# A change to a kernel

A Trainium2 kernel in raw Bass. Each change is traced through the code before it is run; then its result is given, and at the end why.

## The inputs

From the reference program:

~~~python
kernel_name = 'mk_cond_seq_d2_seqx_r2_dc1fb7'
~~~

The reference program's inputs, by name, type and shape:

~~~text
x: float32 [8, 512, 512]
condB_vol: float32 [8]
itok_B_34_63: int32 [8]
fside_Bx16xSxS_0: float32 [8, 16, 512, 512]
mask_Bx1xSxS_bk0: bool [8, 1, 512, 512]
L0_cond_w1: float32 [512, 2048]
L0_cond_b1: float32 [2048]
L0_cond_w2: float32 [2048, 512]
L0_cond_b2: float32 [512]
L0_cond_pd_w: float32 [512, 4]
L0_cond_pd_b: float32 [4]
L0_cond_vqc_w: float32 [2, 4, 3]
L0_cond_pu_w: float32 [4, 512]
L0_cond_pu_b: float32 [512]
L0_cond_q_scale: float32 [1]
L0_cond_ln_g: float32 [512]
L0_cond_ln_b: float32 [512]
L1_cond_W_ada: float32 [512, 1024]
L1_cond_b_ada: float32 [1024]
L1_cond_Wq: float32 [512, 512]
L1_cond_bq: float32 [512]
L1_cond_Wk: float32 [512, 512]
L1_cond_bk: float32 [512]
L1_cond_Wv: float32 [512, 512]
L1_cond_bv: float32 [512]
L1_cond_Wo: float32 [512, 512]
L1_cond_bo: float32 [512]
L1_cond_W1: float32 [512, 2048]
L1_cond_b1: float32 [2048]
L1_cond_W2: float32 [2048, 512]
L1_cond_b2: float32 [512]
L1_cond_g2: float32 [512]
L1_cond_beta2: float32 [512]
~~~

## The kernel

This version passes the check below. Parts that the changes do not touch are left out, as marked.

~~~python
from contextlib import ExitStack
import numpy as np
import concourse.bass as bass
from concourse import mybir
F32 = mybir.dt.float32
F32R = mybir.dt.float32r
BF16 = mybir.dt.bfloat16
U8 = mybir.dt.uint8
I32 = mybir.dt.int32
ALU = mybir.AluOpType
ACT = mybir.ActivationFunctionType
AX = mybir.AxisListType
P = 128
B, S, D, F, H = 8, 512, 512, 2048, 16
HD = D // H
KT = D // P
TT = S // P
FT = F // P
WIRES, LAYERS = 4, 2
DIM = 2 ** WIRES
# ... lines 21 to 55 left out
class Setup:
    LOADS = 9
    def __init__(self, nc, ctx, keep, t, consts, scratch, banks, w_pass, ada_row, ampt, prob):
        sb = lambda n, s, d=F32: ctx.enter_context(nc.sbuf_tensor(f"su_{n}", s, d))
        sem = lambda n: ctx.enter_context(nc.semaphore(f"su_{n}"))
        NV = LAYERS * WIRES * DIM + 4
        self.nc, self.keep, self.t, self.consts, self.scratch = nc, keep, t, consts, scratch
# ... lines 63 to 80 left out
    def load_ident(self, sp):
        sp.dma_start(self.keep.ident[:, :], self.consts["ident"]).then_inc(self.ident_in, 16)
# ... lines 83 to 106 left out
    def reduce_angle(self, link, ang, off, turns):
# ... lines 108 to 111 left out
        link(nc.vector.tensor_scalar(turns, turns, ROUND, None, ALU.subtract))
# ... lines 113 to 116 left out
    def choices(self, dve, link):
        nc, keep = self.nc, self.keep
        dve.wait_ge(self.s_in, 16 * self.LOADS)
        link(nc.vector.tensor_scalar(keep.take_q[:, :], self.vol[:, :], 0.5, None, ALU.is_gt))
        link(nc.vector.tensor_scalar(keep.take_f[:, :], keep.take_q[:, :], -1.0, 1.0, ALU.mult, ALU.add))
        link(nc.vector.scalar_tensor_tensor(self.qs[:, :], self.qs[:, :], -1.0, self.qs[:, :], ALU.mult, ALU.max))
        link(nc.vector.tensor_scalar(keep.q_factor[:, :], keep.take_q[:, :], self.qs[:, 0:1], None, ALU.mult))
# ... lines 124 to 157 left out
    def circuit_out(self, dve, link):
        nc, keep, part = self.nc, self.keep, self.part
# ... lines 160 to 165 left out
        for column, phase, op in ((0, cos_b, ALU.subtract), (1, sin_b, ALU.add)):
            nc.vector.scalar_tensor_tensor(keep.circuit[:, column * DIM:(column + 1) * DIM], re, phase, part[:, column, :],
                                           ALU.mult, op).then_inc(self.circuit_set, 1)
        nc.vector.tensor_copy(keep.zpu[:, :], self.banks[0][0:2 * DIM, :]).then_inc(self.circuit_set, 1)
    def ada_out(self, dve, link, half):
# ... lines 171 to 173 left out
        bank = self.banks[1 - half][0:B, :]
        if half == 0:
            link(nc.vector.tensor_tensor(ada[:, 0, :], bank, ada[:, 0, :], ALU.add))
            nc.vector.tensor_scalar(ada[:, 0, :], ada[:, 0, :], 1.0, None, ALU.add).then_inc(self.ada_rows, 1)
        else:
            nc.vector.tensor_tensor(ada[:, 1, :], bank, ada[:, 1, :], ALU.add).then_inc(self.ada_rows, 1)
# ... lines 180 to 194 left out
    def ada_product(self, pe, half):
        pe.wait_ge(self.silu, 1)
        pe.wait_ge(self.wada_in, 16 * half + 16)
        for k in range(KT):
            mm = self.nc.tensor.matmul(self.banks[1 - half][0:B, :], self.sig[:, k, :], self.wada[:, k, :],
                                       start=k == 0, stop=k == KT - 1)
        mm.then_inc(self.ada_mm, 1)
# ... lines 202 to 208 left out
def ffn_stage(nc, keep, t, table, scratch, l0, out):
# ... lines 210 to 214 left out
    with ExitStack() as ctx:
        sb = lambda n, s, d=F32: ctx.enter_context(nc.sbuf_tensor(f"{L}_{n}", s, d))
        ps = lambda n: ctx.enter_context(nc.psum_tensor(f"{L}_{n}", [P, 512], F32))
        sem = lambda n: ctx.enter_context(nc.semaphore(f"{L}_{n}"))
        w1h, w1l = sb("w1h", [P, KT, F], F32R), sb("w1l", [P, KT, F], F32R)
        w2h, w2l = sb("w2h", [P, FT, D], F32R), sb("w2l", [P, FT, D], F32R)
        xin = sb("xin", [P, TT, D])
        xres = sb("xres", [P, TT, D])
        w_pass = sb("w_pass", [P, TT, D])
        xth, xtl = sb("xth", [P, KT, S], F32R), sb("xtl", [P, KT, S], F32R)
# ... lines 225 to 232 left out
        turn = [ps(f"turn{i}") for i in range(2)]
# ... lines 234 to 237 left out
        turned, xt_hi, xt_lo = map(sem, ("turned", "xt_hi", "xt_lo"))
# ... lines 239 to 242 left out
        if l0:
# ... lines 244 to 257 left out
            setup = Setup(nc, ctx, keep, t, table, scratch, misc, w_pass, ada_row, ampt, prob)
# ... lines 259 to 279 left out
        def _(sp):
            if l0:
                setup.load_ident(sp)
            sp.dma_start(xin[:, :, :], rows(x_src[0])).then_inc(x_in, 16)
# ... lines 284 to 295 left out
            def body(b, first, last):
                if not last:
                    sp.wait_ge(turned, b * KT + KT)
                    sp.dma_start(xin[:, :, :], rows(x_src[b + 1])).then_inc(x_in, 16)
# ... lines 300 to 325 left out
        def _(pool):
# ... lines 327 to 344 left out
            def body(b, first, last):
# ... lines 346 to 353 left out
                if not l0 and not last:
                    norm(xin, b + 1, gain[:, :], offset[:, :])
# ... lines 356 to 362 left out
        def _(act):
            def split_weights(c):
                act.wait_ge(w_in[c % 2], 16 * (c // 2 + 1))
                nc.scalar.activation(chunks[c][1], passing[c % 2][:, :, :], ACT.Copy).then_inc(w_hi, 1)
# ... lines 367 to 371 left out
            def turn_out(b):
                for k in range(KT):
                    act.wait_ge(turned, b * KT + k + 1)
                    nc.scalar.activation(xth[:, k, :], turn[k % 2][:, :], ACT.Copy).then_inc(xt_hi, 1)
            def body(b, first, last):
                if l0:
                    act.wait_ge(p_mm, b + 1)
                    nc.scalar.activation(pt[:, :], misc[0][0:2 * WIRES, :], ACT.Copy).then_inc(pt_out, 1)
                for m in range(FT):
# ... lines 381 to 383 left out
                    nc.scalar.activation(hid[m % 2][:, :], turn[m % 2][:, :], func, bias=b1c[:, m:m + 1]).then_inc(h_act, 1)
# ... lines 385 to 400 left out
                    if l0 and m == 10:
                        act.wait_ge(amp_turned, b + 1)
                        nc.scalar.activation(ampt[:, :], misc[0][0:DIM, :], ACT.Copy).then_inc(ampt_out, 1)
# ... lines 404 to 406 left out
                    if not l0 and not last and m == 6:
                        norm(xin, b + 1)
                if not last:
# ... lines 410 to 415 left out
        def _(dve):
# ... lines 417 to 419 left out
            if l0:
# ... lines 421 to 423 left out
                nc.vector.tensor_tensor(pd[:, :, WIRES:2 * WIRES], pdw[:, :, :], pd[:, :, 0:WIRES].bitcast(F32),
                                        ALU.subtract).then_inc(pd_set, 1)
            def split_weights(c):
                _, hi, lo = chunks[c]
                dve.wait_ge(w_hi, c + 1)
                nc.vector.tensor_tensor(lo, passing[c % 2][:, :, :], hi.bitcast(F32), ALU.subtract).then_inc(w_lo, 1)
# ... lines 430 to 441 left out
            def norm_alone(buf, n, g, o, written):
                norm_stats(buf, n)
                for i in range(TT):
                    link.step(nc.vector.scalar_tensor_tensor(buf[:, i, :], buf[:, i, :], mv[:, i, 0:1], g,
                                                             ALU.subtract, ALU.mult))
# ... lines 447 to 453 left out
            def turn_out(b):
                for k in range(KT):
                    dve.wait_ge(xt_hi, b * KT + k + 1)
                    nc.vector.tensor_tensor(xtl[:, k, :], turn[k % 2][:, :], xth[:, k, :].bitcast(F32), ALU.subtract)\
                        .then_inc(xt_lo, 1)
            def circuit_row(b, first):
                if not first:
                    dve.wait_ge(row_added, b * TT)
                link(nc.vector.tensor_scalar(row[:, :], b2r[:, :], keep.take_f[:, bass.ds(b, 1)], None, ALU.mult))
                nc.vector.scalar_tensor_tensor(row[:, :], pub_row[:, :], keep.q_factor[:, bass.ds(b, 1)], row[:, :],
# ... lines 464 to 488 left out
            def circuit_add(b, i):
                dve.wait_ge(up_mm, b * TT + i + 1)
                dve.wait_ge(row_added, b * TT + i + 1)
                nc.vector.scalar_tensor_tensor(xres[:, i, :], misc[i % 2][:, :], keep.q_factor[:, bass.ds(b, 1)],
# ... lines 493 to 510 left out
            def body(b, first, last):
# ... lines 512 to 514 left out
                else:
                    links = 0 if last else 2 * TT
# ... lines 517 to 519 left out
                for m in range(FT):
# ... lines 521 to 525 left out
                    nc.vector.tensor_tensor(hl[m % 2][:, :], hid[m % 2][:, :], hh[m % 2][:, :].bitcast(F32), ALU.subtract)\
# ... lines 527 to 551 left out
                    if not l0 and not last:
                        if m == 3:
                            dve.wait_ge(x_in, b * 16 + 32)
                            norm_stats(xin, b + 1)
                        if m == 5:
                            norm_shift(b + 1)
                if not last:
                    turn_out(b + 1)
                dve.wait_ge(y_mm, b * FT + FT)
                for i in range(TT):
                    if l0:
                        dve.wait_ge(up_added, b * TT + i + 1)
                        nc.vector.scalar_tensor_tensor(xres[:, i, :], acc[i][:, :], keep.take_f[:, bass.ds(b, 1)],
# ... lines 565 to 569 left out
            if not l0:
                dve.wait_ge(x_in, 16)
                norm_alone(xin, 0, gain[:, :], offset[:, :], True)
# ... lines 573 to 584 left out
        def _(pe):
            def turn_in(b, k, ahead):
# ... lines 587 to 593 left out
                if k >= 2:
                    pe.wait_ge(xt_lo, b * KT + k - 1)
                for i in range(TT):
                    mm = pe.transpose(turn[k % 2][:, i * P:(i + 1) * P], xin[:, i, k * P:(k + 1) * P], keep.ident[:, :])
                mm.then_inc(turned, 1)
            def up(b, m, first):
# ... lines 600 to 604 left out
                split_product(pe, turn[m % 2][:, :], [(w1h[:, k, cut], w1l[:, k, cut], xth[:, k, :], xtl[:, k, :])
                                                      for k in range(KT)]).then_inc(h_mm, 1)
            def down(b, m, first):
# ... lines 608 to 612 left out
                for i in range(TT):
# ... lines 614 to 616 left out
                    mm = pe.matmul(acc[i][:, :], hh[m % 2][:, cut], w2l[:, m, :], start=False, stop=m == FT - 1)
                mm.then_inc(y_mm, 1)
            def circuit(b, m, first):
                if m == 2:
# ... lines 621 to 623 left out
                    for i in range(TT):
                        mm = pe.transpose(misc[1][:, i * 2 * WIRES:(i + 1) * 2 * WIRES], pt[:, i * P:(i + 1) * P],
                                          keep.ident[0:2 * WIRES, 0:2 * WIRES])
                    mm.then_inc(p_turned, 1)
                if m == 9:
                    pe.wait_ge(amp_out, b * 4 + 4)
                    for i in range(TT):
                        mm = pe.transpose(misc[0][0:DIM, i * P:(i + 1) * P], amp[:, i, :], keep.ident[:, :])
                    mm.then_inc(amp_turned, 1)
                if m == 11:
                    wait_apart(pe, passed_pe, (ampt_out, b + 1))
                    pe.matmul(misc[1][0:2 * DIM, :], keep.circuit[:, :], ampt[:, :], start=True, stop=True)\
                        .then_inc(state_mm, 1)
                if m >= 12:
# ... lines 638 to 642 left out
                    pe.matmul(misc[i % 2][:, :], prob[:, i * P:(i + 1) * P], keep.zpu[:, :], start=True, stop=True)\
# ... lines 644 to 651 left out
                    pe.wait_ge(setup.ada_rows, 1)
                if m == 11:
                    setup.ada_product(pe, 1)
                    pe.wait_ge(setup.ada_rows, 2)
            def body(b, first, last):
                pe.wait_ge(xt_lo, b * KT + KT)
                if l0:
                    if first:
                        pe.wait_ge(pd_set, 1)
                    else:
                        pe.wait_ge(up_added, b * TT)
                    for k in range(KT):
                        pe.matmul(misc[0][:, :], pd[:, k, :], xth[:, k, :], start=k == 0, stop=False)
                        mm = pe.matmul(misc[0][:, :], pd[:, k, :], xtl[:, k, :], start=False, stop=k == KT - 1)
                    mm.then_inc(p_mm, 1)
                for m in range(FT):
                    up(b, m, first)
                    if m >= 2:
                        down(b, m - 2, first)
                    if l0:
                        circuit(b, m, first)
                    if l0 and first:
                        setup_step(m)
                for half in range(2):
                    if not last:
                        turn_in(b + 1, 2 * half, True)
                        turn_in(b + 1, 2 * half + 1, True)
                    down(b, FT - 2 + half, first)
            if l0:
                pe.wait_ge(setup.ident_in, 16)
            for k in range(KT):
                turn_in(0, k, False)
            each_batch(pe, body)
def each_pair(eng, body):
    body(0, 0, True, False)
    with eng.Fori(0, (B - 2) // 2) as i:
        body(i * 2 + 1, 1, False, False)
        body(i * 2 + 2, 0, False, False)
    body(B - 1, (B - 1) % 2, False, True)
def attention_stage(nc, keep, t, scratch):
# ... lines 692 to 701 stand in the diff
        sem = lambda n: ctx.enter_context(nc.semaphore(f"at_{n}"))
        weight = {n: (sb(f"w{n}h", [P, KT, D], F32R), sb(f"w{n}l", [P, KT, D], F32R)) for n in "kqvo"}
        xin, xres = sb("xin", [P, TT, D]), sb("xres", [P, TT, D])
        xth, xtl = sb("xth", [P, KT, S], F32R), sb("xtl", [P, KT, S], F32R)
        cth, ctl = sb("cth", [P, KT, S], F32R), sb("ctl", [P, KT, S], F32R)
        nat = [sb(f"nat{i}", [P, 4, S], F32R) for i in range(2)]
        v = [sb(f"v{i}", [P, KT, D]) for i in range(2)]
        bias = sb("bias", [P, SLOTS, S])
        mask8, mask = sb("mask8", [P, TT, S], U8), sb("mask", [P, TT, S], BF16)
        pt = [sb(f"pt{i}", [P, GROUP, KT, P]) for i in range(2)]
        over_by, normal = sb("over_by", [P, S]), sb("normal", [P, S])
        spread = normal[:, :].rearrange("p (n d) -> p n d", d=HD)
        neg_top, sums, inv = sb("neg_top", [P, SLOTS]), sb("sums", [P, UNITS]), sb("inv", [P, PHASE])
        bqc, bkc, bvc = sb("bqc", [P, KT]), sb("bkc", [P, KT]), sb("bvc", [P, KT])
        bor = sb("bor", [P, D])
        score = [ps(f"score{i}") for i in range(GROUP)]
        turn = [ps(f"turn{i}") for i in range(2)]
        gen, ctx_ps = ps("gen"), ps("ctx")
        consts_in, w_hi, w_lo, bq_set = map(sem, ("consts_in", "w_hi", "w_lo", "bq_set"))
        w_in = [sem(f"w_in{i}") for i in range(4)]
        x_in, xres_in, stored, mask_in, mask_set = map(sem, ("x_in", "xres_in", "stored", "mask_in", "mask_set"))
        bias_in = [[sem(f"bias_in{r}{i}") for i in range(2)] for r in range(4)]
        masked, score_mm, scored, exped, turned, pt_even, pt_odd, pv_mm = map(sem, (
            "masked", "score_mm", "scored", "exped", "turned", "pt_even", "pt_odd", "pv_mm"))
        x_mm, nat_mm, v_mm, o_mm, over_mm = map(sem, ("x_mm", "nat_mm", "v_mm", "o_mm", "over_mm"))
        xt_hi, xt_lo, nat_hi, nat_lo, v_out, o_out, over_out = map(sem, (
            "xt_hi", "xt_lo", "nat_hi", "nat_lo", "v_out", "o_out", "over_out"))
        inv_set, spread_set, normed, ct_hi, ct_lo, res_ready = map(sem, (
            "inv_set", "spread_set", "normed", "ct_hi", "ct_lo", "res_ready"))
        passed_dve, passed_sp = sem("passed_dve"), sem("passed_sp")
        columns = lambda n: t[f"L1_cond_{n}"].rearrange("(m p) -> p m", p=P)
        consts = [(bqc[:, :], columns("bq")), (bkc[:, :], columns("bk")), (bvc[:, :], columns("bv")),
                  (bor[:, :], t["L1_cond_bo"].partition_broadcast(P))]
        passing = [bias[:, 4 * c:4 * c + 4, :] for c in range(4)]
        chunks = [(t[f"L1_cond_W{n}"].rearrange("(k p) n -> p k n", p=P), *weight[n]) for n in "kqvo"]
        nat_count = lambda b, tile, query: b * 8 + (2 * tile + query + 1)
        block = ctx.enter_context(nc.Block())
        def following(b, m, last):
            if m + 1 < BLOCKS:
                return b, m + 1
            return None if last else (b + 1, 0)
        @block.sync
        def _(sp):
            sp.dma_start(xin[:, :, :], rows(scratch["x1"][0])).then_inc(x_in, 16)
# ... lines 746 to 760 left out
            def body(b, odd, first, last):
                for m in range(BLOCKS):
                    if m == 0 and not last:
                        wait_apart(sp, passed_sp, (x_mm, b * KT + KT))
                        sp.dma_start(xin[:, :, :], rows(scratch["x1"][b + 1])).then_inc(x_in, 16)
                    if m == 1 and not last:
                        wait_apart(sp, passed_sp, (mask_set, b * TT + TT))
                        sp.dma_start(mask8[:, :, :], rows(t["mask_Bx1xSxS_bk0"][b + 1, 0])).then_inc(mask_in, 16)
                    if m == 4 and not first:
                        wait_apart(sp, passed_sp, (o_out, b * TT))
                        sp.dma_start(rows(scratch["x2"][b - 1]), xres[:, :, :]).then_inc(stored, 16)
                    if m == 8:
                        if not first:
                            wait_apart(sp, passed_sp, (stored, b * 16))
                        sp.dma_start(xres[:, :, :], rows(scratch["x1"][b])).then_inc(xres_in, 16)
                    if m + 4 < BLOCKS or not last:
                        for i in range(2):
                            wait_apart(sp, passed_sp, (turned, b * UNITS + GROUP * m + 2 * i + 2))
                            load_bias(b + (m + 4) // BLOCKS, (m + 4) % BLOCKS, i)
            each_pair(sp, body)
            for i in range(TT):
                sp.wait_ge(o_out, (B - 1) * TT + i + 1)
                sp.dma_start(rows(scratch["x2"][B - 1])[:, i, :], xres[:, i, :]).then_inc(stored, 16)
            sp.wait_ge(stored, 16 * (B - 1 + TT))
        @block.gpsimd
        def _(pool):
            pool.wait_ge(consts_in, 16 * len(consts))
            def body(b, odd, first, last):
                for m in range(BLOCKS):
                    if m < TT:
                        pool.wait_ge(mask_set, b * TT + m + 1)
                    for j in range(GROUP):
                        if j % 2 == 0:
                            pool.wait_ge(bias_in[m % 4][j // 2], b * 64 + 16 * (m // 4 + 1))
                        tile = bias[:, m % 4 * 4 + j, :]
                        nc.gpsimd.tensor_tensor(tile, tile, mask[:, m % TT, :], ALU.add).then_inc(masked, 1)
                    if m == 13:
                        pool.wait_ge(xres_in, b * 16 + 16)
                        for i in range(TT):
                            nc.gpsimd.tensor_tensor(xres[:, i, :], xres[:, i, :], bor[:, :], ALU.add).then_inc(res_ready, 1)
            each_pair(pool, body)
        @block.scalar
        def _(act):
# ... lines 804 to 812 stand in the diff
                nc.scalar.activation(nat[tile % 2][:, QH if query else KH, :], bank[:, :], ACT.Identity, bias=column).then_inc(nat_hi, 1)
            def values(b, odd, i, bank):
                act.wait_ge(v_mm, b * TT + i + 1)
                nc.scalar.activation(v[odd][:, i, :], bank[:, :], ACT.Copy).then_inc(v_out, 1)
            def exp(b, m, j):
                n = GROUP * m + j
                act.wait_ge(scored, b * UNITS + n + 1)
                tile = bias[:, n % SLOTS, :]
                nc.scalar.activation(tile, tile, ACT.Exp, bias=neg_top[:, n % SLOTS:n % SLOTS + 1], scale=-1.0,
                                     accum_out=sums[:, n:n + 1]).then_inc(exped, 1)
            def turn_out(b, m, j, first):
                act.wait_ge(turned, b * UNITS + GROUP * m + j + 1)
                if j == 0 and not (first and m < 2):
                    act.wait_ge(pv_mm, b * BLOCKS + m - 1)
                nc.scalar.activation(pt[m % 2][:, j, :, :].rearrange("p k q -> p (k q)"), turn[0][:, :], ACT.Copy).then_inc(pt_even, 1)
            def over(b, phase, alone=False):
                act.wait_ge(over_mm, b * PHASES + phase + 1)
                if not alone or phase:
                    act.wait_ge(normed, b * PHASES + phase)
                nc.scalar.activation(over_by[:, :], turn[0][:, :], ACT.Copy).then_inc(over_out, 1)
            def context_hi(b, phase, alone=False):
                act.wait_ge(normed, b * PHASES + phase + 1)
                if phase == 0 and not alone:
                    act.wait_ge(o_mm, b * TT)
                nc.scalar.activation(cth[:, phase, :], normal[:, :], ACT.Identity, bias=bvc[:, phase:phase + 1]).then_inc(ct_hi, 1)
# ... lines 838 to 844 stand in the diff
            split_weights(2)
            nat_hi_of(0, 0, 1, ctx_ps)
            split_weights(3)
            for i in range(TT):
                values(0, 0, i, (gen, ctx_ps)[i % 2])
            for j in range(GROUP):
                exp(0, 0, j)
            def body(b, odd, first, last):
                for m in range(BLOCKS):
                    phase, u = divmod(m, TT)
                    if u == 0 and phase:
                        over(b, phase - 1, first)
# ... lines 857 to 879 stand in the diff
                    elif u == 0 and not first:
                        context_hi(b - 1, PHASES - 1)
                    turn_out(b, m, 2, first)
                    if after:
                        exp(*after, 2)
                        exp(*after, 3)
            each_pair(act, body)
            over(B - 1, PHASES - 1)
            context_hi(B - 1, PHASES - 1)
        @block.vector
        def _(dve):
            dve.wait_ge(consts_in, 16 * len(consts))
            nc.vector.tensor_scalar(bqc[:, :], bqc[:, :], Q_SCALE, None, ALU.mult).then_inc(bq_set, 1)
            def split_weights(c):
                _, hi, lo = chunks[c]
                dve.wait_ge(w_hi, c + 1)
                if c == 1:
                    for k in range(KT):
                        ins = nc.vector.scalar_tensor_tensor(lo[:, k, :], passing[1][:, k, :], Q_SCALE, hi[:, k, :].bitcast(F32),
                                                             ALU.mult, ALU.subtract)
                        if k == KT - 1:
                            ins.then_inc(w_lo, 1)
                else:
                    nc.vector.tensor_tensor(lo[:, :, :], passing[c], hi[:, :, :].bitcast(F32), ALU.subtract).then_inc(w_lo, 1)
            def set_mask(b, u, first):
                if u == 0:
                    dve.wait_ge(mask_in, b * 16 + 16)
# ... lines 907 to 915 stand in the diff
                nc.vector.scalar_tensor_tensor(nat[tile % 2][:, lo, :], bank[:, :], (bqc if query else bkc)[:, tile:tile + 1],
                                               nat[tile % 2][:, hi, :].bitcast(F32), ALU.add, ALU.subtract).then_inc(nat_lo, 1)
            def output(b, i, bank):
                dve.wait_ge(o_mm, b * TT + i + 1)
                dve.wait_ge(res_ready, b * TT + i + 1)
                nc.vector.tensor_tensor(xres[:, i, :], bank[:, :], xres[:, i, :], ALU.add).then_inc(o_out, 1)
            def scores(b, m, j):
                n = GROUP * m + j
                slot = n % SLOTS
                wait_apart(dve, passed_dve, (masked, b * UNITS + n + 1), (score_mm, b * UNITS + n + 1))
                nc.vector.tensor_tensor_reduce(bias[:, slot, :], score[j][:, :], bias[:, slot, :], -1.0, -MASKED,
                                               ALU.add, ALU.min, neg_top[:, slot:slot + 1]).then_inc(scored, 1)
            def turn_out(b, m, j, first):
                dve.wait_ge(turned, b * UNITS + GROUP * m + j + 1)
                if j == 1 and not (first and m < 2):
                    dve.wait_ge(pv_mm, b * BLOCKS + m - 1)
                nc.vector.tensor_copy(pt[m % 2][:, j, :, :].rearrange("p k q -> p (k q)"), turn[1][:, :]).then_inc(pt_odd, 1)
            def inverse(b, phase, alone=False):
                dve.wait_ge(exped, b * UNITS + (phase + 1) * PHASE)
                if not alone or phase:
                    dve.wait_ge(ct_lo, b * PHASES + phase)
                nc.vector.reciprocal(inv[:, :], sums[:, phase * PHASE:(phase + 1) * PHASE]).then_inc(inv_set, 1)
                dve.wait_ge(inv_set, b * PHASES + phase + 1)
                nc.vector.tensor_copy(spread, inv[:, :].unsqueeze(2).to_broadcast([P, PHASE, HD])).then_inc(spread_set, 1)
            def normalize(b, phase):
                dve.wait_ge(pv_mm, b * BLOCKS + TT * phase + TT)
                dve.wait_ge(over_out, b * PHASES + phase + 1)
                nc.vector.tensor_tensor(normal[:, :], ctx_ps[:, :], over_by[:, :], ALU.mult).then_inc(normed, 1)
            def context_lo(b, phase):
                dve.wait_ge(ct_hi, b * PHASES + phase + 1)
                nc.vector.scalar_tensor_tensor(ctl[:, phase, :], normal[:, :], bvc[:, phase:phase + 1],
# ... lines 947 to 953 stand in the diff
            nat_lo_of(0, 0, 1, ctx_ps)
            for u in range(TT):
                set_mask(0, u, True)
            split_weights(3)
            for j in range(GROUP):
                scores(0, 0, j)
            def body(b, odd, first, last):
                for m in range(BLOCKS):
# ... lines 962 to 981 stand in the diff
                        normalize(b, phase - 1)
                    elif u == 0 and not first:
                        normalize(b - 1, PHASES - 1)
                    if u == TT - 1:
                        inverse(b, phase, first)
# ... lines 987 to 993 stand in the diff
                    if u == 0 and phase:
                        context_lo(b, phase - 1)
                    elif u == 0 and not first:
                        context_lo(b - 1, PHASES - 1)
                    turn_out(b, m, 3, first)
                    if m >= 11 and m < 11 + TT and not last:
                        set_mask(b + 1, m - 11, False)
            each_pair(dve, body)
            normalize(B - 1, PHASES - 1)
            context_lo(B - 1, PHASES - 1)
            for i in range(TT):
                output(B - 1, i, (gen, score[0], score[1], score[2])[i])
        @block.tensor
        def _(pe):
            ALL = range(3 * KT)
            def part(out, steps, operands):
                for s in steps:
                    k, term = divmod(s, 3)
# ... lines 1012 to 1022 stand in the diff
                cut = slice(tile * P, (tile + 1) * P)
                mm = part(bank[:, :], steps, lambda k: (wh[:, k, cut], wl[:, k, cut], xth[:, k, :], xtl[:, k, :]))
                if steps[-1] == 3 * KT - 1:
                    mm.then_inc(nat_mm, 1)
            def values(b, i, steps, bank):
                wh, wl = weight["v"]
                cut = slice(i * P, (i + 1) * P)
                mm = part(bank[:, :], steps, lambda k: (xth[:, k, cut], xtl[:, k, cut], wh[:, k, :], wl[:, k, :]))
                if steps[-1] == 3 * KT - 1:
                    mm.then_inc(v_mm, 1)
            def output(b, i, steps, bank):
                if i == 0 and steps[0] == 0:
                    pe.wait_ge(ct_lo, b * PHASES + PHASES)
                wh, wl = weight["o"]
                cut = slice(i * P, (i + 1) * P)
                mm = part(bank[:, :], steps, lambda k: (cth[:, k, cut], ctl[:, k, cut], wh[:, k, :], wl[:, k, :]))
                if steps[-1] == 3 * KT - 1:
                    mm.then_inc(o_mm, 1)
            def over(b, phase):
                pe.wait_ge(spread_set, b * PHASES + phase + 1)
                pe.wait_ge(pt_even, b * (UNITS // 2) + 2 * (TT * phase + TT))
                for u in range(TT):
                    mm = pe.transpose(turn[0][:, u * P:(u + 1) * P], normal[:, u * P:(u + 1) * P], keep.ident[:, :])
                mm.then_inc(over_mm, 1)
            def scores(b, m, first=False):
                tile, u = divmod(m, TT)
                if u == 0:
                    pe.wait_ge(nat_lo, nat_count(b, tile, 1))
                if m or not first:
                    pe.wait_ge(scored, b * UNITS + GROUP * m)
                for q, k in ((QH, KH), (QL, KH), (QH, KL)):
                    for j in range(GROUP):
                        head = nat[tile % 2][j * HD:(j + 1) * HD, :, :]
                        mm = pe.matmul(score[j][:, :], head[:, q, u * P:(u + 1) * P], head[:, k, :],
                                       start=(q, k) == (QH, KH), stop=k == KL)
                        if k == KL:
                            mm.then_inc(score_mm, 1)
            def context(b, odd, m, first):
                tile, u = divmod(m, TT)
                pe.wait_ge(pt_even, b * (UNITS // 2) + 2 * m + 2)
                pe.wait_ge(pt_odd, b * (UNITS // 2) + 2 * m + 2)
                if m == 0:
                    pe.wait_ge(v_out, b * TT + TT)
                if u == 0 and not (first and m == 0):
                    pe.wait_ge(normed, b * PHASES + tile)
                for k in range(KT):
                    for j in range(GROUP):
                        h = GROUP * tile + j
                        mm = pe.matmul(ctx_ps[j * HD:(j + 1) * HD, u * P:(u + 1) * P], v[odd][:, k, h * HD:(h + 1) * HD],
                                       pt[m % 2][:, j, k, :], start=k == 0, stop=k == KT - 1)
                mm.then_inc(pv_mm, 1)
            def turn_unit(b, m, j, first):
                n = GROUP * m + j
                pe.wait_ge(exped, b * UNITS + n + 1)
                if not first or n >= 2:
                    pe.wait_ge(pt_odd if n % 2 else pt_even, b * (UNITS // 2) + n // 2)
                if j == 0 and m % TT == 0 and not (first and m == 0):
                    pe.wait_ge(over_out, b * PHASES + m // TT)
                for k in range(KT):
# ... lines 1082 to 1101 stand in the diff
            def beside(b, m, j, first, last):
                some = range(3 * j, 3 * j + 3)
# ... lines 1104 to 1110 stand in the diff
                elif m in VALUES and not last:
                    if j == 0:
                        gen_free(b, m, first)
                    values(b + 1, VALUES[m], some, gen)
# ... lines 1115 to 1129 stand in the diff
                project(0, 0, query, ALL, (gen, ctx_ps)[query])
            pe.wait_ge(w_lo, 3)
            for i in range(TT):
                if i < 2:
                    pe.wait_ge(nat_lo, i + 1)
                else:
# ... lines 1136 to 1141 stand in the diff
                    after = following(b, m, last)
                    if after:
                        scores(*after)
                    if m:
                        context(b, odd, m - 1, first)
# ... lines 1147 to 1163 stand in the diff
            pe.wait_ge(scored, B * UNITS)
            for i in range(TT):
                output(B - 1, i, ALL, (gen, score[0], score[1], score[2])[i])
class Keep:
    def __init__(self, nc, ctx):
        sb = lambda n, s: ctx.enter_context(nc.sbuf_tensor(n, s, F32))
        self.ident = sb("ident", [P, P])
        self.circuit = sb("circuit", [DIM, 2 * DIM])
        self.zpu = sb("zpu", [2 * DIM, D])
        self.take_q = sb("take_q", [P, B])
        self.take_f = sb("take_f", [P, B])
        self.q_factor = sb("q_factor", [P, B])
def build(nc, t, consts, out):
    scratch = {"x1": nc.dram_tensor("x1_scratch", (B, S, D), F32, kind="Internal").ap(),
               "x2": nc.dram_tensor("x2_scratch", (B, S, D), F32, kind="Internal").ap(),
               "ada": nc.dram_tensor("ada_scratch", (B, 2 * D), F32, kind="Internal").ap()}
    with ExitStack() as ctx, nc.allow_non_contiguous_dma(reason="small bias vectors as columns"):
        keep = Keep(nc, ctx)
        ffn_stage(nc, keep, t, consts, scratch, True, scratch["x1"])
        attention_stage(nc, keep, t, scratch)
        ffn_stage(nc, keep, t, consts, scratch, False, out)
def circuit_constants():
    bit = lambda i, w: i >> (WIRES - 1 - w) & 1
    def permuted(l):
        to = []
        for i in range(DIM):
            v = [bit(i, w) for w in range(WIRES)]
            for c in range(WIRES):
                if v[c]:
                    v[(c + l + 1) % WIRES] ^= 1
            to.append(sum(x << (WIRES - 1 - w) for w, x in enumerate(v)))
        return to
    to1, to2 = permuted(0), permuted(1)
    from1 = [to1.index(k) for k in range(DIM)]
    entry = {(0, 0): np.pi / 2, (0, 1): np.pi, (1, 0): 0.0, (1, 1): np.pi / 2}
    voff = np.zeros((DIM, LAYERS * WIRES * DIM + 4), np.float64)
    vcoef = np.zeros((DIM, 2, LAYERS * WIRES * 3), np.float64)
    for k in range(DIM):
        for w in range(WIRES):
            for i in range(DIM):
                voff[k, w * DIM + i] = entry[bit(from1[k], w), bit(i, w)]
# ... lines 1205 to 1213 left out
def constants():
# ... lines 1215 to 1217 left out
    c = {"ident": np.eye(P), "freqs": freqs.reshape(2, P).T, "voff": voff, "vcoef": vcoef, "zsign": zsign}
# ... lines 1219 to 1239 left out
~~~

## The check

Each version is built for the chip and then run in the instruction-level simulator with its race detector on. The run must end, and the outputs must be finite and agree with the reference within bounds. A version can fail by a data race, a semaphore race, a deadlock, NaN or inf, wrong values, a read of memory that it has not written, or a refusal by the build. The simulator fills memory that was never written with NaN and refuses most reads of bytes that still belong to an earlier tile.

## Change 1, to the kernel above

~~~diff
--- before.py
+++ after.py
@@ -692,10 +692,9 @@
     GROUP, BLOCKS, PHASES = 4, H // 4 * TT, H // 4
     UNITS, PHASE, SLOTS = GROUP * BLOCKS, GROUP * TT, 16
     QH, QL, KH, KL = range(4)
-    KEYS = {0: (1, 0), 1: (1, 1), 4: (2, 0), 5: (2, 1), 6: (3, 0), 7: (3, 1), 10: (4, 0), 11: (4, 1)}
-    OUTS = {2: (0, 1), 3: (2, 3)}
-    TURNS = {8: (0, 1), 9: (2, 3)}
-    VALUES = {12: 0, 13: 1, 14: 2, 15: 3}
+    KEYS = {0: (1, 1), 4: (2, 0), 5: (2, 1), 6: (3, 0), 7: (3, 1), 9: (4, 0), 10: (4, 1), 15: (5, 0)}
+    OUTS = {1: (0,), 2: (1,), 3: (2, 3)}
+    VALUES = {11: 0, 12: 1, 13: 2, 14: 3}
     with ExitStack() as ctx:
         sb = lambda n, s, d=F32: ctx.enter_context(nc.sbuf_tensor(f"at_{n}", s, d))
         ps = lambda n: ctx.enter_context(nc.psum_tensor(f"at_{n}", [P, 512], F32))
@@ -804,9 +803,9 @@
             def split_weights(c):
                 act.wait_ge(w_in[c], 16)
                 nc.scalar.activation(chunks[c][1][:, :, :], passing[c], ACT.Copy, scale=Q_SCALE if c == 1 else 1.0).then_inc(w_hi, 1)
-            def turn_hi(b, k):
+            def turn_hi(b, k, bank):
                 act.wait_ge(x_mm, b * KT + k + 1)
-                nc.scalar.activation(xth[:, k, :], turn[k % 2][:, :], ACT.Copy).then_inc(xt_hi, 1)
+                nc.scalar.activation(xth[:, k, :], bank[:, :], ACT.Copy).then_inc(xt_hi, 1)
             def nat_hi_of(b, tile, query, bank):
                 act.wait_ge(nat_mm, nat_count(b, tile, query))
                 column = (bqc if query else bkc)[:, tile:tile + 1]
@@ -838,7 +837,7 @@
             act.wait_ge(consts_in, 16 * len(consts))
             split_weights(0)
             for k in range(KT):
-                turn_hi(0, k)
+                turn_hi(0, k, turn[k % 2])
             split_weights(1)
             act.wait_ge(bq_set, 1)
             nat_hi_of(0, 0, 0, gen)
@@ -857,23 +856,28 @@
                     elif u == 0 and not first:
                         over(b - 1, PHASES - 1)
                     before = m - 1
+                    if m == 8 and not last:
+                        turn_hi(b + 1, 0, turn[1])
+                    if m == 9 and not last:
+                        turn_hi(b + 1, 2, turn[0])
+                        turn_hi(b + 1, 3, turn[1])
                     if before in KEYS:
                         tile, query = KEYS[before]
                         if tile < KT:
                             nat_hi_of(b, tile, query, gen)
                         elif not last:
-                            nat_hi_of(b + 1, 0, query, gen)
-                    if before in TURNS and not last:
-                        for k in TURNS[before]:
-                            turn_hi(b + 1, k)
+                            nat_hi_of(b + 1, tile - KT, query, gen)
+                    if m == 0:
+                        nat_hi_of(b, 1, 0, gen)
                     if before in VALUES and not last:
                         values(b + 1, 1 - odd, VALUES[before], gen)
-                    if m == 0 and not first:
-                        values(b, odd, TT - 1, gen)
                     after = following(b, m, last)
                     turn_out(b, m, 0, first)
                     if after:
                         exp(*after, 0)
+                    if m == 8 and not last:
+                        turn_hi(b + 1, 1, gen)
+                    if after:
                         exp(*after, 1)
                     if u == 0 and phase:
                         context_hi(b, phase - 1, first)
@@ -907,9 +911,9 @@
                 if not first:
                     dve.wait_ge(masked, b * UNITS - UNITS + GROUP * (BLOCKS - TT + u + 1))
                 nc.vector.tensor_scalar(mask[:, u, :], mask8[:, u, :], MASKED, None, ALU.mult).then_inc(mask_set, 1)
-            def turn_lo(b, k):
+            def turn_lo(b, k, bank):
                 dve.wait_ge(xt_hi, b * KT + k + 1)
-                nc.vector.tensor_tensor(xtl[:, k, :], turn[k % 2][:, :], xth[:, k, :].bitcast(F32), ALU.subtract).then_inc(xt_lo, 1)
+                nc.vector.tensor_tensor(xtl[:, k, :], bank[:, :], xth[:, k, :].bitcast(F32), ALU.subtract).then_inc(xt_lo, 1)
             def nat_lo_of(b, tile, query, bank):
                 dve.wait_ge(nat_hi, nat_count(b, tile, query))
                 hi, lo = (QH, QL) if query else (KH, KL)
@@ -947,7 +951,7 @@
                                                cth[:, phase, :].bitcast(F32), ALU.add, ALU.subtract).then_inc(ct_lo, 1)
             split_weights(0)
             for k in range(KT):
-                turn_lo(0, k)
+                turn_lo(0, k, turn[k % 2])
             split_weights(1)
             nat_lo_of(0, 0, 0, gen)
             split_weights(2)
@@ -962,20 +966,24 @@
                     phase, u = divmod(m, TT)
                     after = following(b, m, last)
                     before = m - 1
+                    if m == 8 and not last:
+                        turn_lo(b + 1, 0, turn[1])
+                    if m == 9 and not last:
+                        turn_lo(b + 1, 2, turn[0])
                     if before in KEYS:
                         tile, query = KEYS[before]
                         if tile < KT:
                             nat_lo_of(b, tile, query, gen)
                         elif not last:
-                            nat_lo_of(b + 1, 0, query, gen)
+                            nat_lo_of(b + 1, tile - KT, query, gen)
+                    if m == 0:
+                        nat_lo_of(b, 1, 0, gen)
                     if before in OUTS and not first:
-                        output(b - 1, OUTS[before][1], gen)
-                    if before in TURNS and not last:
-                        turn_lo(b + 1, TURNS[before][0])
+                        output(b - 1, OUTS[before][-1], gen)
                     if after:
                         scores(*after, 0)
-                    if before in TURNS and not last:
-                        turn_lo(b + 1, TURNS[before][1])
+                    if m == 9 and not last:
+                        turn_lo(b + 1, 3, turn[1])
                     if after:
                         scores(*after, 1)
                     if u == 0 and phase:
@@ -987,7 +995,9 @@
                     turn_out(b, m, 1, first)
                     if after:
                         scores(*after, 2)
-                    if m in OUTS and not first:
+                    if m == 8 and not last:
+                        turn_lo(b + 1, 1, gen)
+                    if m in OUTS and len(OUTS[m]) == 2 and not first:
                         output(b - 1, OUTS[m][0], gen)
                     if after:
                         scores(*after, 3)
@@ -1012,11 +1022,11 @@
                     ah, al, bh, bl = operands(k)
                     mm = pe.matmul(out, al if term == 1 else ah, bl if term == 2 else bh, start=s == 0, stop=s == 3 * KT - 1)
                 return mm
-            def turn_x(b, k):
+            def turn_x(b, k, bank):
                 if k == 0:
                     pe.wait_ge(x_in, b * 16 + 16)
                 for i in range(TT):
-                    mm = pe.transpose(turn[k % 2][:, i * P:(i + 1) * P], xin[:, i, k * P:(k + 1) * P], keep.ident[:, :])
+                    mm = pe.transpose(bank[:, i * P:(i + 1) * P], xin[:, i, k * P:(k + 1) * P], keep.ident[:, :])
                 mm.then_inc(x_mm, 1)
             def project(b, tile, query, steps, bank):
                 wh, wl = weight["q" if query else "k"]
@@ -1082,20 +1092,18 @@
                     mm = pe.transpose(turn[n % 2][:, k * P:(k + 1) * P], bias[:, n % SLOTS, k * P:(k + 1) * P], keep.ident[:, :])
                 mm.then_inc(turned, 1)
             def gen_free(b, m, first):
-                if m == 0:
-                    pe.wait_ge(v_out, b * TT + TT)
-                elif m in OUTS and m - 1 not in OUTS:
+                if m in OUTS and m - 1 in OUTS:
+                    pe.wait_ge(o_out, b * TT - TT + OUTS[m][0])
+                elif m in OUTS or (m == 4 and first):
                     pe.wait_ge(nat_lo, nat_count(b, 1, 1))
-                elif m in OUTS:
-                    pe.wait_ge(o_out, b * TT - TT + OUTS[m][0])
-                elif m == 4 and not first:
+                elif m == 4:
                     pe.wait_ge(o_out, b * TT)
-                elif m == 4:
-                    pe.wait_ge(nat_lo, nat_count(b, 1, 1))
                 elif m in VALUES and VALUES[m]:
                     pe.wait_ge(v_out, b * TT + TT + VALUES[m])
                 elif m in VALUES:
                     pe.wait_ge(nat_lo, nat_count(b + 1, 0, 1))
+                elif m == 15:
+                    pe.wait_ge(v_out, b * TT + 2 * TT)
                 else:
                     tile, query = KEYS[m]
                     pe.wait_ge(nat_lo, nat_count(b, tile, query) - 1)
@@ -1104,7 +1112,7 @@
                 if m in KEYS and (KEYS[m][0] < KT or not last):
                     if j == 0:
                         gen_free(b, m, first)
-                        if m == 10:
+                        if m == 9:
                             pe.wait_ge(xt_lo, b * KT + 2 * KT)
                     tile, query = KEYS[m]
                     project(b, tile % KT, query, some, gen)
@@ -1115,15 +1123,20 @@
                 elif m in OUTS and not first:
                     if j == 0:
                         gen_free(b, m, first)
-                    if j < 2:
+                    if len(OUTS[m]) == 1:
+                        output(b - 1, OUTS[m][0], some, gen)
+                    elif j < 2:
                         output(b - 1, OUTS[m][0], range(6 * j, 6 * j + 6), gen)
                     elif j == 3:
                         pe.wait_ge(o_out, b * TT - TT + OUTS[m][1])
                         output(b - 1, OUTS[m][1], ALL, gen)
+                elif m == 8 and j == 1 and not last:
+                    pe.wait_ge(nat_lo, nat_count(b, 3, 1))
+                    turn_x(b + 1, 1, gen)
             for k in range(KT):
                 if k >= 2:
                     pe.wait_ge(xt_lo, k - 1)
-                turn_x(0, k)
+                turn_x(0, k, turn[k % 2])
             pe.wait_ge(xt_lo, KT)
             for query in range(2):
                 pe.wait_ge(w_lo, query + 1)
@@ -1136,6 +1149,8 @@
                     pe.wait_ge(v_out, i - 1)
                 values(0, i, ALL, (gen, ctx_ps)[i % 2])
             scores(0, 0, True)
+            pe.wait_ge(v_out, TT - 1)
+            project(0, 1, 0, ALL, gen)
             pe.wait_ge(w_lo, 4)
             def body(b, odd, first, last):
                 for m in range(BLOCKS):
@@ -1147,17 +1162,22 @@
                     elif not first:
                         context(b - 1, 1 - odd, BLOCKS - 1, False)
                     for j in range(GROUP):
-                        if m - 1 in TURNS and j < 2 and not last:
-                            pe.wait_ge(xt_lo, b * KT + KT + TURNS[m - 1][j] + 1)
+                        if m == 8 and j == 1 and not last:
+                            pe.wait_ge(xt_lo, b * KT + KT + 1)
+                        elif m == 9 and j < 2 and not last:
+                            pe.wait_ge(xt_lo, b * KT + KT + 3 + j)
                         turn_unit(b, m, j, first)
                         beside(b, m, j, first, last)
-                    if m in TURNS and not last:
-                        pe.wait_ge(pt_even, b * (UNITS // 2) + 2 * m + 2)
-                        pe.wait_ge(pt_odd, b * (UNITS // 2) + 2 * m + 2)
-                        for k in TURNS[m]:
-                            turn_x(b + 1, k)
                     if m % TT == TT - 1:
                         over(b, m // TT)
+                    if m == 7 and not last:
+                        pe.wait_ge(pt_odd, b * (UNITS // 2) + 2 * m + 2)
+                        turn_x(b + 1, 0, turn[1])
+                    if m == 8 and not last:
+                        pe.wait_ge(pt_even, b * (UNITS // 2) + 2 * m + 2)
+                        turn_x(b + 1, 2, turn[0])
+                        pe.wait_ge(pt_odd, b * (UNITS // 2) + 2 * m + 2)
+                        turn_x(b + 1, 3, turn[1])
             each_pair(pe, body)
             context(B - 1, (B - 1) % 2, BLOCKS - 1, False)
             pe.wait_ge(nat_lo, nat_count(B - 1, 3, 1))
~~~

### Trace

1. Hunks, in order.
- Tables: `KEYS` moves (1,0) to block 15 as `(5, 0)`, and tile 4 to blocks 9 and 10. `OUTS` spreads over 1, 2, 3, `VALUES` over 11 to 14, and `TURNS` is removed.
- ACT `turn_hi`, DVE `turn_lo`, PE `turn_x`: these take a `bank`; the prologue keeps `turn[k % 2]`.
- ACT body: k=0 from `turn[1]` and k=1 from `gen` at m=8, k=2 and 3 at m=9. `nat_hi_of(b, 1, 0, gen)` is added at m=0, and `values` at m=0 is removed.
- DVE body: the same for `turn_lo` and `nat_lo_of`; `output` is indexed by `[-1]`.
- PE `gen_free`: cases reordered, `m == 0` wait on `v_out` removed, `m == 15` added.
- PE `beside`: `xt_lo` wait at m=9, single outputs, and `turn_x(b + 1, 1, gen)` at m=8, j=1.
- PE prologue: `project(0, 1, 0, ALL, gen)`.
- PE body: new `xt_lo` waits, `turn_x` after blocks 7 and 8.

2. Counts. KT=TT=GROUP=4, BLOCKS=16, UNITS=64. `nat_count` gives (0,0)=8b+1 up to (3,1)=8b+8, (4,0)=8b+9, (4,1)=8b+10, (5,0)=8b+11. PE increments `nat_mm` for b=0 in this order: prologue 1, 2, 3; m=0 gives 4; m=4 to 7 give 5 to 8; m=9, 10, 15 give 9, 10, 11. For b=1, m=0 gives 12 = nat_count(1,1,1). For b=7, tiles 4 and 5 are skipped and the total is 64. ACT and DVE consume in the same order: 8b+3 at m=0, 8b+4 at m=1. Since `before` never equals 15, (5,0) is consumed only by the `m == 0` line, once.

3. The chain of `gen` writers on PE and their waits.
- Prologue (1,0): `values` 0 and 2 use `gen`; `v_out >= 3` covers ACT's copy of i=2.
- m=0, (1,1): the else branch waits `nat_lo >= 8b+3`, DVE's read of (1,0), which follows `nat_hi`.
- m=1, output 0: 0 is not in `OUTS`, so it waits `nat_lo >= 8b+4`.
- m=2: `o_out >= 4b-3`, DVE's output 0 at m=2. m=3: `4b-2`, output 1 at the start of DVE m=3. At j=3: `4b-1`, output 2 in mid m=3.
- m=4: `o_out >= 4b`, output 3 at DVE m=4; for b=0, `nat_lo >= 4`.
- m=5 to 7: 8b+5, 8b+6, 8b+7.
- m=8, j=1: `nat_lo >= 8b+8`.
- m=9: `nat_lo >= 8b+8` and `xt_lo >= 4b+8`, which covers the k=1 read of `gen`.
- m=10: 8b+9. m=11: 8b+10. m=12 to 14: `v_out >= 4b+5, +6, +7`. m=15: `4b+8`, ACT's `values` for before=14.
Each overwrite follows the last reader. The tail waits `nat_lo >= 64` before using `gen`.

4. Is `xth` overwritten while batch b still projects from it? ACT m=8 `turn_hi(b + 1, 0, turn[1])` waits `x_mm >= 4b+5` and comes before `nat_hi_of(b, 3, 1)`. `x_mm` is raised by the transposes after block 7, issued after the (3,1) matmuls of m=7. The Trainium skill, page "PSUM — Partial Sum Buffer", states that matmuls start and complete in program order, so these reads of `xth` and `xtl` have ended. `xtl` follows through `xt_hi`. The m=15 projection of batch b-1 is earlier still.

5. Which data does (5,0) use? At m=15 `xth` holds batch b+1, weight tile `5 % 4 = 1`, destination `nat[1]` slot KH. ACT writes it at m=0 of b+1 after `nat_mm >= 8b+11`. The last reader of `nat[1]` is `scores(b, 15)`, issued at the start of PE m=14, before that projection. Tile 4 writes `nat[0]` KH after `nat_mm` 8b+9 (PE m=9), but `nat[0]` holds tile 2, whose scores cover blocks 8 to 11.

6. That overlap needs following. `scores(*after)` runs one block ahead: `scores(b, 10)` at the start of PE m=9, `scores(b, 11)` at the start of PE m=10. `scores(b, 11)` has tile=2 and reads `head[:, k, :]` of `nat[0]` for KH and KL. The (4,0) projection ends in `beside(b, 9, 3)` and raises `nat_mm` to 8b+9, before `scores(b, 11)` is issued. In the passing code (4,0) ran at m=10, after `scores(b, 11)`, so `nat_mm` ordered the write behind that read.

7. What orders the write now? ACT m=10: u=2, so no `over`; `before=9`, tile 4, `nat_hi_of(b + 1, 0, 0, gen)` waits only `nat_mm >= 8b+9` and writes `nat[0][:, KH, :]`. ACT's earlier waits at m=9 are `turned` for (9,0) and (9,2), `pv_mm >= 16b+8`, and `scored` for block 10. All are raised without `scores(b, 11)`. On PE, `scores(b, 11)` has u=3, so it waits only `scored >= 64b+44`, DVE's scores of block 10 at DVE m=9. That carries no `nat_hi` 8b+9. The two accesses are unordered from b=0: ACT writes `nat[0]` KH while PE reads it. DVE m=10 `nat_lo_of` writes KL after `nat_hi` alone, which is a second unordered write against the (QH, KL) matmuls. If the write wins, block 11 uses the next batch's keys. The query (4,1) at PE m=10 follows `scores(b, 11)` and is ordered by `nat_mm` 8b+10.

8. Turn banks, met earlier at m=7 to 9. `turn_x(b + 1, 0, turn[1])` waits `pt_odd >= 32b+16`, the copy of (7,3). `turn_unit(b, 8, 1)` waits `xt_lo >= 4b+5`. After block 8, `pt_even` and `pt_odd >= 32b+18` free both banks. At m=9, j=0 and j=1 wait 4b+7 and 4b+8. `x_mm`, `xt_hi` and `xt_lo` all rise in order k=0, 1, 2, 3. `over(b, 1)` uses `turn[0]` only, released by `over_out` at (8,0). ACT and DVE reads of one bank are separated by `xt_hi`.

9. Deadlock before the race? ACT m=8 `turn_hi` k=1 needs PE (8,1). That needs `exped` for (8,1) from ACT m=7, `xt_lo` 4b+5 and `nat_lo` 8b+8 from the start of DVE m=8, all earlier. DVE's `turn_lo` k=1 follows `turn_out(8, 1)` and `scores(9, 2)`, both available. PE m=9 j=0 waits `xt_lo` 4b+8, which DVE gives after `scores(10, 0)`; PE issued `scores(b, 10)` before. ACT's `over` is skipped at m=0 of b=0, and in the prologue `nat_mm` 3 needs only `v_out` 3. There is no cycle in these blocks.

10. `xin` reload: SP waits `x_mm >= 4b+4` at m=0, and `turn_x` k=0 waits `x_in >= 16(b+1)+16`, as before. With the m=0 `v_out` wait removed, `context` m=0 still waits `v_out >= 4b+4`. No space changes.

11. Weighing. The `gen` chain, turn banks and counts close on quoted waits. Moving (4,0) to block 9 leaves ACT's write of `nat[0]` KH and DVE's write of KL unordered against PE's `scores(b, 11)`. The missing order holds on every schedule and is first met in batch 0, block 10. Wrong values could follow, but only after the run ends. The forecast is a data race on `nat[0]`.

Verdict before the run: it fails with a data race (chance of passing: 3 in 100).

### Result

The version failed with a data race.

~~~text
RaceCondition: Single-core race (core 0)
WRITE(at_nat0) without proper synchronization with prior op READ(at_nat0) which is PE instruction #4015, but this WRITE is only synchronized with PE instructions through #4010.
Prior Instruction I-8589 :  PE Matmult out=[dt.float32@at_score0_set:[[512, 128], [1, 512]]] in=[dt.float32r@at_nat0_set+1024:[[2048, 32], [1, 512]], dt.float32r@at_nat0_set+896:[[2048, 32], [1, 128]]] start_tensor_calc=False stop_tensor_calc=False tile_size=(32, 128) tile_position=(0, 0) 
Current Instruction I-4392 : ACT Activation wait:S[at_nat_mm]>=9 out=[dt.float32r@at_nat0_set+1024:[[2048, 128], [1, 512]]] in=[dt.float32@at_gen_set:[[512, 128], [1, 512]], dt.float32@at_bkc_set:[[4, 128], [1, 1]], 1, 0] func=ActivationFunctionType.Identity  update:S[at_nat_hi]++1
~~~

## Trying a fix

Steps 6 and 7 found this fault. The message's write is ACT's `nat_hi_of` for (4,0) at block 10 of batch 0, waiting only `at_nat_mm` 9. PE #4015 is a (QH, KH) matmul of `scores(0, 11)` into `score[0]`, beyond the covered #4010.

~~~diff
--- before.py
+++ after.py
@@ -867,4 +867,6 @@
                             nat_hi_of(b, tile, query, gen)
                         elif not last:
+                            if m == 10:
+                                act.wait_ge(score_mm, b * UNITS + GROUP * (m + 2))
                             nat_hi_of(b + 1, tile - KT, query, gen)
                     if m == 0:
~~~

`score_mm` at 64b+48 ends every matmul of `scores(b, 11)`, so ACT's KH write follows its reads, and DVE's KL write inherits the order through `nat_hi`. The new risk is a cycle, but PE block 10 starts from `exped` of ACT block 8, copies of block 9 and `scored` 64b+44 of DVE block 9, none needing ACT block 10. The other tile moves keep their readers ahead. A second fault in left-out code remains possible. Chance of passing: 90 in 100.

The patched version passed the check.

The run confirms that waiting for `score_mm` at 64b+48 before ACT's KH write satisfies the check; the patched version was not run on a chip. The patch cures the fault and keeps every table of the change. The try's "(QH, KH) matmul" is false: offset 896 is QL, 512, plus 3·128, so the matmul is (QL, KH).

## Why change 1 failed

The rule comes from the code and the message: of PE's own work, a wait on `nat_mm` orders the write only behind that up to and including the incrementing matmul. The original `10: (4, 0)` put that projection after `scores(b, 11)`.

A chip is exposed too: the Trainium skill, page "Trainium Architecture — The Big Picture", says engines synchronize only through semaphores. Block 11 could read the next batch's keys (not run).

The trace in hindsight. Steps 6 and 7 decided it, and their finding holds. Step 7's list of ACT's waits at m=9 is incomplete: `turn_hi` for k=2 and 3 also waits `x_mm >= 4b+7` and `4b+8`. PE raises both after block 8, before `scores(b, 11)`, so they do not order the write either. The second unordered write of step 7, DVE's write of KL after `nat_hi` alone, is not reported, since the run stopped at KH. The patched version orders it as well, because the `nat_hi` that it waits for now follows ACT's wait on `score_mm`. Step 10 takes `wait_apart`, whose definition is left out, as a plain wait.

To carry over. When a schedule table moves a producer to an earlier block and its result lands in a two-slot buffer such as `nat[tile % 2]`, find the last reader of the slot's old contents, allowing for look-ahead like `scores(*after)`. Check that this reader is a compute instruction issued on the same engine before the compute instruction whose semaphore releases the overwrite, or that some other wait, chain of waits or explicit drain, such as a wait on the reader's own semaphore, orders the overwrite behind the reader.
